# A change to a kernel

A Trainium2 kernel in raw Bass. Each change is traced through the code before it is run; then its result is given, and at the end why.

## The inputs

From the reference program:

~~~python
kernel_name = 'mk_perceiver_d1_seqx_r8_d2a0ea'
~~~

The reference program's inputs, by name, type and shape:

~~~text
x: float32 [128, 32, 128]
ctx_768: float32 [128, 257, 96]
L0_xattn_Wq: float32 [128, 1024]
L0_xattn_Wk: float32 [96, 1024]
L0_xattn_Wv: float32 [96, 1024]
L0_xattn_Wo: float32 [1024, 128]
L0_xattn_bo: float32 [128]
L0_attn_mix_k: float32 [1, 1, 128]
L0_attn_mix_v: float32 [1, 1, 128]
L0_attn_mix_r: float32 [1, 1, 128]
L0_attn_W_key: float32 [128, 128]
L0_attn_W_value: float32 [128, 128]
L0_attn_W_receptance: float32 [128, 128]
L0_attn_W_output: float32 [128, 128]
L0_attn_time_decay: float32 [16]
L0_attn_time_first: float32 [16]
L0_ffn_Wr: float32 [8, 128]
L0_ffn_br: float32 [8]
L0_ffn_W1: float32 [8, 512, 128]
L0_ffn_b1: float32 [8, 512]
L0_ffn_W2: float32 [8, 128, 512]
L0_ffn_b2: float32 [8, 128]
~~~

## The kernel

This version passes the check below. Parts that the changes do not touch are left out, as marked.

~~~python
from contextlib import ExitStack
import concourse.bass as bass
from concourse import mybir
ALU = mybir.AluOpType
ACT = mybir.ActivationFunctionType
AX = mybir.AxisListType
F32 = mybir.dt.float32
F16 = mybir.dt.float16
I32 = mybir.dt.int32
U32 = mybir.dt.uint32
P = 128
EPS = 1e-5
FMAX = 3.4028234663852886e38
def wait(eng, sem, value):
    if isinstance(value, int) and value <= 0:
        return
    eng.wait_ge(sem, value)
class Chain:
    def __init__(self, eng, sem):
        self.eng, self.sem, self.base, self.count = eng, sem, 0, 0
    def at(self, base):
        self.base, self.count = base, 0
    def link(self, ins):
        self.count += 1
        ins.then_inc(self.sem, 1)
        self.eng.wait_ge(self.sem, self.base + self.count)
    def mark(self, ins):
        self.count += 1
        ins.then_inc(self.sem, 1)
def perceiver_layer_kernel(nc, x, ctx, ctxT, WqT, WkT, WvT, Wo, bo, mixT, W4T, WrT, br, W1T, b1T_d, W2T, b2, out):
    B, N, C = x.shape
    _, M, CC = ctx.shape
    HD = WqT.shape[0]
    H = 16
    D = HD // H
    SCALE = float(D) ** -0.5
    TOK = B * N
    G = TOK // P
    GB = P // N
    QT = H * N // P
    Q = H * N
    MC = M // P
    LAST = M - 1
    assert M == MC * P + 1 and Q == 512
    NP2 = 2
    CH = 8
    CT = G // CH
    SEQ = CT * GB
    T = CT * P
    E = WrT.shape[1]
    FF = W1T.shape[2]
    FC = FF // P
    HS = C // H
    R3 = 3
    MG = 2
    MS = MG * GB
    MT = MG * P
    MCH = G // MG
    LR = R3 * QT
    RW = C + 3
    NT = G + E
    UN = 4
    PK = 8
    NK = NT // PK
    FAR = 1 << 20
    top = ExitStack()
    def sb(name, shape, dt=F32):
        return top.enter_context(nc.sbuf_tensor(name, shape, dt))
    def sem(name):
        return top.enter_context(nc.semaphore(name))
    with top:
        bank = [top.enter_context(nc.psum_tensor(f"bank{i}", [P, 512], F32)) for i in range(8)]
        R = sb("R", [P, G, RW])
        X = R[:, :, 0:C]
        identf = sb("identf", [P, P])
# ... lines 76 to 92 left out
        NQ = 4
        GQ = G // NQ
# ... lines 95 to 161 left out
        s_cTh = sem("s_cTh")
        s_z = [sem(f"s_z{i}") for i in range(NP2)]
        s_cT = sem("s_cT")
        s_q = sem("s_q")
        s_qh = sem("s_qh")
        s_ql = sem("s_ql")
        s_S = sem("s_S")
        s_nmax = sem("s_nmax")
        s_exp = sem("s_exp")
        s_rs = sem("s_rs")
        s_pn = sem("s_pn")
        s_ehi = sem("s_ehi")
        s_elo = sem("s_elo")
        s_left = sem("s_left")
        s_L12 = sem("s_L12")
        s_T = sem("s_T")
        s_Th = sem("s_Th")
        s_Tl = sem("s_Tl")
        s_PV = sem("s_PV")
        s_Oh = sem("s_Oh")
        s_Ol = sem("s_Ol")
        s_y = sem("s_y")
        s_res = sem("s_res")
        s_w2 = sem("s_w2")
        s_tab = sem("s_tab")
        s_texp = sem("s_texp")
        s_tdve = sem("s_tdve")
        s_m = {n: sem("m_" + n) for n in ("w", "zero", "stat", "mv", "rs", "rs2", "xd", "xn", "xT", "xc", "k", "v", "r", "ek", "er", "er1", "sum",
                                          "esum", "dx", "mdx", "xm", "ekv", "fab", "cs", "st", "scl", "sst", "dn", "num", "dm",
                                          "rec", "o", "y", "res", "stat3")}
        s_w3 = sem("s_w3")
        s_w3r = [sem(f"s_w3r{h}") for h in range(4)]
        s_w3h = sem("s_w3h")
# ... lines 195 to 207 left out
        s_store = [sem(f"s_store{u}") for u in range(4)]
        s_t = {n: sem("t_" + n) for n in ("xn", "xT", "xh", "xl", "h", "hr", "hh", "hl", "y", "yb", "out")}
        block = top.enter_context(nc.Block())
        arena = ExitStack()
        def asb(name, shape, dt=F32):
            return arena.enter_context(nc.sbuf_tensor(name, shape, dt))
        x1h = asb("x1h", [P, TOK], F16)
        x1l = asb("x1l", [P, TOK], F16)
        bob = asb("bob", [P, C])
        Ahi = asb("Ahi", [P, H, CC], F16)
        Alo = asb("Alo", [P, H, CC], F16)
        Bhi = asb("Bhi", [CC, H, C], F16)
        Blo = asb("Blo", [CC, H, C], F16)
        raw = asb("raw", [P, NP2, GB, MC, CC])
        NC8 = NP2 * GB
        chi = asb("chi", [P, NC8, MC, CC], F16)
        clo = asb("clo", [P, NC8, MC, CC], F16)
        c256 = asb("c256", [P, CC])
        c256h = asb("c256h", [P, CC], F16)
        c256l = asb("c256l", [P, CC], F16)
        rawT = asb("rawT", [CC, NP2, GB, M])
        Z = asb("Z", [P, NP2, GB, QT, CC], F16)
        MP = M + 1
        cT = asb("cT", [CC, 4, 2, MP], F16)
        qh = asb("qh", [CC, NP2, GB, Q], F16)
        ql = asb("ql", [CC, NP2, GB, Q], F16)
        nmax = asb("nmax", [P, NP2, QT])
        sums = asb("sums", [P, NP2, QT])
        rsum = asb("rsum", [P, NP2, QT])
        Pe = asb("Pe", [P, NP2, QT, M])
        Pn = asb("Pn", [P, NP2, QT, M])
        e12p = asb("e12p", [P, NP2, P], F16)
        Th = asb("Th", [P, NP2, MC, Q], F16)
        Tl = asb("Tl", [P, NP2, MC, Q], F16)
        L12 = asb("L12", [P, NP2, P], F16)
        Oh = asb("Oh", [CC, NP2, H, P], F16)
        Ol = asb("Ol", [CC, NP2, H, P], F16)
        warena = ExitStack()
        wqT = warena.enter_context(nc.sbuf_tensor("wqT", [P, H // 2, P], F32))
        wkT = warena.enter_context(nc.sbuf_tensor("wkT", [P, H // 2, CC], F32))
        wvT = warena.enter_context(nc.sbuf_tensor("wvT", [P, H // 2, CC], F32))
        wo_r = warena.enter_context(nc.sbuf_tensor("wo_r", [P, H // 2, C], F32))
        warena.close()
        arena.close()
        late = ExitStack()
        def lsb(name, shape, dt=F32):
            return late.enter_context(nc.sbuf_tensor(name, shape, dt))
        w1r = lsb("w1r", [P, E, FF])
        w2fr = lsb("w2fr", [P, E, FF])
# ... lines 257 to 279 left out
        before = lsb("before", [P, G, E])
# ... lines 281 to 297 left out
        hh = lsb("hh", [P, UN, FC, P], F16)
        hl = lsb("hl", [P, UN, FC, P], F16)
        yb = lsb("yb", [P, UN, C + 1])
        yout = lsb("yout", [P, UN, C])
# ... lines 302 to 304 left out
        zdram = nc.dram_tensor("last_rows", [R3, B, CC], F16, kind="Internal").ap()
        SB = (0, 1, 2, 0)
        xt_dram = x.rearrange("(g b) n c -> (b n) g c", b=GB)
        out_rows = out.rearrange("b n c -> (b n) c")
        sorted_rows = nc.dram_tensor("sorted_rows", [NT * P, RW], F32, kind="Internal").ap()
        ctx_main = ctx[:, 0:MC * P, :].rearrange("b (p s) c -> p b s c", s=MC)
        def heads(buf, k):
            return buf[:, :, :].rearrange("p (q two) c -> p two q c", two=2)[:, k % 2, 4 * (k // 2):4 * (k // 2) + 4, :]
        def where(it, j):
            return 8 * it + j, 2 * it + j // GB, j % GB, (j // GB) % NP2
        def pe_scores(n, par, b, s4, tiles):
            wait(nc.tensor, s_cTh, n + 1)
            wait(nc.tensor, s_cT, n + 1)
            for t in tiles:
                wait(nc.tensor, s_exp, QT * n + 1 if t == 3 else QT * (n - 1) + (t or 3) + 1)
                for k, (w, c) in enumerate(((qh, 0), (qh, 1), (ql, 0))):
                    last = nc.tensor.matmul(bank[SB[t]][:, 0:M], w[:, par, b, t * P:(t + 1) * P],
                                            cT[:, s4, c, 0:M], start=(k == 0), stop=(k == 2))
                last.then_inc(s_S, 1)
        QB = (0, 1, 2, 3)
        def pe_q(k, c, tok, b=3, free=None):
            wait(nc.tensor, s_ql, k if free is None else free)
            for hh in range(QT):
                h = QT * c + hh
                for k, (w, a) in enumerate(((Ahi, x1h), (Ahi, x1l), (Alo, x1h))):
                    last = nc.tensor.matmul(bank[b][0:CC, hh * P:(hh + 1) * P], w[:, h, :], a[:, tok],
                                            start=(k == 0), stop=(k == 2))
            last.then_inc(s_q, 1)
        def pe_pv(n, par, s8, gp, b, pairs):
            wait(nc.tensor, s_Ol, n)
            k = 0
            for w, p, s in ((chi, Th, s_Th), (clo, Th, None), (chi, Tl, s_Tl)):
                for c in range(MC):
                    if s is not None:
                        wait(nc.tensor, s, MC * n + c + 1)
                    nc.tensor.matmul(bank[6][0:CC, :], w[:, s8, c, :], p[:, par, c, :], start=(k == 0), stop=False)
                    k += 1
            wait(nc.tensor, s_L12, n + 1)
            if b == 0:
                wait(nc.tensor, s_z[gp], 16 * QT * pairs)
            for t in range(QT):
                last = nc.tensor.matmul(bank[6][0:CC, t * P:(t + 1) * P], Z[:, gp, b, t, :], L12[:, par, :],
                                        start=False, stop=(t == QT - 1))
            last.then_inc(s_PV, 1)
        def pe_y(n, part, par):
            wait(nc.tensor, s_res, n - 5)
            if n_static(n) == 5:
                wait(nc.tensor, s_abl, 8)
            for h in range(part * QT, part * QT + QT):
                for k, (o, w) in enumerate(((Oh, Bhi), (Oh, Blo), (Ol, Bhi))):
                    last = nc.tensor.matmul(bank[7][:, 512 - C:512], o[:, par, h, :], w[:, h, :],
                                            start=(h == part * QT and k == 0), stop=(h == part * QT + QT - 1 and k == 2))
            last.then_inc(s_y, 1)
        def pe_probsT(n, par, c):
            wait(nc.tensor, s_Tl, MC * (n - 1) + c + 1)
            for t in range(QT):
                last = nc.tensor.transpose(bank[4 + c][:, t * P:(t + 1) * P], Pn[:, par, t, c * P:(c + 1) * P],
                                           identf[:, :])
            last.then_inc(s_T, 1)
        def n_static(n):
            return n if isinstance(n, int) else None
        def exists(n, last=B):
            return not isinstance(n, int) or 0 <= n < last
        def pe_step(it, j):
            n, g, jj, gp = where(it, j)
            if exists(n + 1):
                if (j + 1) % GB == 0:
                    wait(nc.tensor, s_ql, n + 5)
                pe_scores(n + 1, ((j + 1) // GB) % NP2, (j + 1) % GB, (j + 1) % 4, (0, 1, 2))
            if exists(n + 5):
                pe_mix_free(it, j)
                pe_q(n + 5, (j + 1) % GB, bass.ds(P * (g + 1 + (jj + 1) // GB), P))
            if exists(n + 1):
                pe_scores(n + 1, ((j + 1) // GB) % NP2, (j + 1) % GB, (j + 1) % 4, (3,))
            if exists(n - 1):
                pe_pv(n - 1, (j - 1) % NP2, (j - 1) % NC8, ((j - 1) // GB) % NP2, (j - 1) % GB,
                      it + 1 + (j - 1) // NC8)
            if exists(n - 5):
                if jj == 1:
                    wait(nc.tensor, s_Ol, GB * g)
                wait(nc.tensor, s_L12, n if n_static(n) is None else min(n, B))
                pe_y(n, (jj + 3) % GB, gp if jj == 0 else 1 - gp)
            if exists(n):
                wait(nc.tensor, s_elo, n + 1)
                wait(nc.tensor, s_L12, n)
                nc.tensor.transpose(bankh[7][:, 0:P], e12p[:, n_par(j), :], ident[:, :]).then_inc(s_left, 1)
                wait(nc.tensor, s_pn, n + 1)
                pe_probsT(n, n_par(j), 0)
            pe_mix(it, j, n)
            pe_early(n)
            if exists(n):
                pe_probsT(n, n_par(j), 1)
        def chunk(it, back):
            c = it - back
            return c if exists(c, MCH) else None
        UNIT = {4: 1, 6: 2, 8: 3, 10: 4, 12: 5, 14: 6, 20: 7}
        def pe_early(n):
            n = n_static(n)
            if n is not None and -1 <= n < 3:
                k = n + 1
                wait(nc.tensor, s_ql, n + 6)
                wait(nc.tensor, s_wvo, 32)
                for a in range(4):
                    lo, pair = (k % 2) * D, k // 2 * 4 + a
                    last = nc.tensor.matmul(bank[3][0:CC, a * C:(a + 1) * C], wvT[lo:lo + D, pair, :],
                                            wo_r[lo:lo + D, pair, :], start=True, stop=True)
                last.then_inc(s_ab, 1)
            if n in UNIT:
                wait(nc.tensor, s_ql, n + 6)
                wait(nc.tensor, s_xn1, UNIT[n] + 1)
                pe_norm_T(UNIT[n] % 2, 3, s_x1T)
        def act_early(n):
            n = n_static(n)
            if n is not None and -1 <= n < 3:
                k = n + 1
                wait(nc.scalar, s_ab, 5 + k)
                nc.scalar.activation(heads(Bhi, k), bank[3][0:CC, :].rearrange("p (a c) -> p a c", a=4), ACT.Copy)\
                    .then_inc(s_abh, 1)
            if n in UNIT:
# ... lines 424 to 432 left out
        def act_x1h(u):
            wait(nc.scalar, s_x1T, u + 1)
            nc.scalar.activation(x1h[:, T * u:T * (u + 1)], bank[3][:, :], ACT.Copy).then_inc(s_x1h, 1)
        def dve_x1l(u):
            wait(nc.vector, s_x1h, u + 1)
            nc.vector.tensor_tensor(x1l[:, T * u:T * (u + 1)], bank[3][:, :], x1h[:, T * u:T * (u + 1)],
                                    ALU.subtract).then_inc(s_x1l, 1)
        def dve_moments1(groups):
            for k in groups:
                if k % GQ == 0:
                    nc.vector.wait_ge(s_x[k // GQ], 16)
                nc.vector.bn_stats(stats[:, k, :], X[:, k, :]).then_inc(s_ln, 1)
            for k in groups:
                nc.vector.wait_ge(s_ln, k + 1)
                nc.vector.bn_aggr(mv1[:, k, :], stats[:, k, :]).then_inc(s_mv1, 1)
        def dve_norm1(u):
            wait(nc.vector, s_x1T, u - 1)
            wait(nc.vector, s_rst1, u // 2 + 1)
            for t in range(CT):
                k = CT * u + t
                last = nc.vector.tensor_scalar(xn[:, u % 2, t, :], X[:, k, :], mv1[:, k, 0:1], rst1[:, k:k + 1],
                                               ALU.subtract, ALU.mult)
            last.then_inc(s_xn1, 1)
# ... lines 456 to 482 left out
        def dve_early_end(n):
            n = n_static(n)
            if n is not None and -1 <= n < 3:
                k = n + 1
                wait(nc.vector, s_abh, 5 + k)
                nc.vector.tensor_tensor(heads(Blo, k), bank[3][0:CC, :].rearrange("p (a c) -> p a c", a=4),
                                        heads(Bhi, k), ALU.subtract).then_inc(s_abl, 1)
            if n in UNIT:
                dve_x1l(UNIT[n])
# ... lines 492 to 509 left out
        def pool_bo(u):
            wait(nc.gpsimd, s_bob, 16)
            wait(nc.gpsimd, s_xn1, u + 1)
            xc = X[:, CT * u:CT * (u + 1), :]
            nc.gpsimd.tensor_tensor(xc, xc, bob[:, :].unsqueeze(1).broadcast_to([P, CT, C]), ALU.add).then_inc(s_bo, 1)
        def pool_early(n):
            n = n_static(n)
            if n in (2, 6, 10):
                pool_rstd1({2: 1, 6: 2, 10: 3}[n])
            if n in UNIT:
                pool_bo(UNIT[n])
            if n == 3:
                pool_tables()
        def pool_tables():
            nc.gpsimd.iota(tt[:, :], pattern=[[1, N + 1]], base=0, channel_multiplier=0,
                           allow_small_or_imprecise_dtypes=True).then_inc(s_tab, 1)
            nc.gpsimd.memset(onesn[:, :], 1.0).then_inc(s_tab, 1)
            nc.gpsimd.memset(blk[:, :], 1.0).then_inc(s_tab, 1)
# ... lines 528 to 557 left out
        def pe_mix_bank(it, j, n):
            if exists(n + 5):
                wait(nc.tensor, s_ql, n + 6)
            else:
                wait(nc.tensor, s_ql, B)
                pe_mix_free(it, j)
        def pe_mix(it, j, n):
            if j == -1 and chunk(it, 2) is not None:
                c = it - 2
                pe_mix_bank(it, j, n)
                wait(nc.tensor, s_m["xn"], c + 1)
                for t in range(MG):
                    last = nc.tensor.transpose(bank[3][:, t * P:(t + 1) * P], xn2[:, t, :], identf[:, :])
                last.then_inc(s_m["xT"], 1)
            if j == 0 and chunk(it, 2) is not None:
                c = it - 2
                pe_mix_bank(it, j, n)
                wait(nc.tensor, s_m["xc"], c + 1)
                if n_static(it) == 2:
                    wait(nc.tensor, s_m["w"], 2)
                    wait(nc.tensor, s_tab, 5)
                    wait(nc.tensor, s_w2, 32)
                nc.tensor.matmul(bank[3][:, 0:MT], wka[:, :], xT33[:, :, 1:N + 1], start=True, stop=False)
                nc.tensor.matmul(bank[3][:, 0:MT], wkb[:, :], xT33[:, :, 0:N], start=False, stop=True)\
                    .then_inc(s_m["k"], 1)
            if j == 5 and chunk(it, 3) is not None:
                c = it - 3
                pe_mix_bank(it, j, n)
                wait(nc.tensor, s_m["o"], c + 1)
                for t in range(MG):
                    last = nc.tensor.matmul(bank[3][:, t * P:(t + 1) * P], oT[:, t * P:(t + 1) * P],
                                            w2T[:, 3, :], start=True, stop=True)
                last.then_inc(s_m["y"], 1)
            if j == 1 and chunk(it, 2) is not None:
                c = it - 2
                pe_mix_bank(it, j, n)
                wait(nc.tensor, s_m["ek"], c + 1)
                nc.tensor.matmul(bank[3][:, 0:MT], blk[:, :], ek[:, :], start=True, stop=True).then_inc(s_m["sum"], 1)
            if j == 2 and chunk(it, 2) is not None:
                c = it - 2
                pe_mix_bank(it, j, n)
                wait(nc.tensor, s_m["xm"], c + 1)
                nc.tensor.matmul(bank[3][:, 0:MT], w2T[:, 1, :], xm[:, 0, :], start=True, stop=True).then_inc(s_m["v"], 1)
            if j == 3 and chunk(it, 2) is not None:
                c = it - 2
                pe_mix_bank(it, j, n)
                wait(nc.tensor, s_m["xm"], c + 1)
                nc.tensor.matmul(bank[3][:, 0:MT], w2T[:, 2, :], xm[:, 1, :], start=True, stop=True).then_inc(s_m["r"], 1)
        def n_par(j):
            return j % NP2
        def act_step(it, j):
            n, g, jj, gp = where(it, j)
            if exists(n - 1):
                wait(nc.scalar, s_PV, n - 2)
                for c in range(MC):
                    wait(nc.scalar, s_T, MC * (n - 1) + c + 1)
                    nc.scalar.activation(Th[:, n_par(j - 1), c, :], bank[4 + c][:, :], ACT.Copy).then_inc(s_Th, 1)
            for t in range(QT):
                if t == 2 and exists(n + 4):
                    if (j + 4) % GB == 0:
                        wait(nc.scalar, s_ctxT[((j + 4) // GB) % NP2],
                             16 * (it + 1 + ((j + 4) // GB - ((j + 4) // GB) % NP2) // NP2))
                    act_cT(n + 4, (j + 4) % 4, ((j + 4) // GB) % NP2, (j + 4) % GB)
                if exists(n + 1):
                    if t == 0:
                        wait(nc.scalar, s_elo, n)
                    wait(nc.scalar, s_nmax, QT * (n + 1) + t + 1)
                    nc.scalar.activation(Pe[:, n_par(j + 1), t, :], bank[SB[t]][:, 0:M], ACT.Exp,
                                         bias=nmax[:, n_par(j + 1), t:t + 1],
                                         accum_out=sums[:, n_par(j + 1), t:t + 1]).then_inc(s_exp, 1)
                if t == 2 and exists(n + 5):
                    act_q(n + 5, (gp + 1 + (jj + 1) // GB) % NP2, (j + 1) % GB)
            if exists(n - 1):
                if (j - 1) % GB == 0:
                    wait(nc.scalar, s_y, GB * (g - 1))
                wait(nc.scalar, s_PV, n)
                nc.scalar.activation(Oh[:, ((j - 1) // GB) % NP2, :, ((j - 1) % GB) * N:((j - 1) % GB + 1) * N],
                                     bank[6][0:CC, :].rearrange("p (h t) -> p h t", h=H), ACT.Copy).then_inc(s_Oh, 1)
            act_mix(it, j)
            act_early(n)
        def act_cT(n, s4, par, b):
            wait(nc.scalar, s_S, QT * (n - 3))
            nc.scalar.activation(cT[:, s4, 0, 0:M], rawT[:, par, b, :], ACT.Copy).then_inc(s_cTh, 1)
        def act_mix(it, j):
            if j == -1 and chunk(it, 2) is not None:
# ... lines 643 to 645 left out
                wait(nc.scalar, s_m["xT"], c + 1)
                nc.scalar.activation(xT33[:, :, 1:N + 1], time(bank[3][:, 0:MT]), ACT.Copy).then_inc(s_m["xc"], 1)
            if j == 0 and chunk(it, 2) is not None:
                c = it - 2
# ... lines 650 to 652 left out
            if j == 1 and chunk(it, 2) is not None:
# ... lines 654 to 656 left out
                wait(nc.scalar, s_m["sum"], c + 1)
                nc.scalar.activation(esum[:, :], bank[3][:, 0:MT], ACT.Copy).then_inc(s_m["esum"], 1)
            if j == 3 and chunk(it, 2) is not None:
                c = it - 2
# ... lines 661 to 664 left out
                wait(nc.scalar, s_m["er"], c + 1)
                nc.scalar.activation(er1[:, :], er[:, :], ACT.Copy, bias=1.0).then_inc(s_m["er1"], 1)
        def q_view(buf, par, c):
            return buf[:, par, :, c * P:(c + 1) * P].rearrange("p b (h t) -> p h b t", h=QT)
        def act_q(k, par, c, b=3):
            wait(nc.scalar, s_q, k + 1)
            wait(nc.scalar, s_S, QT * (k - c) - QT * GB)
            nc.scalar.activation(q_view(qh, par, c), bank[b][0:CC, :].rearrange("p (h b t) -> p h b t", h=QT, b=GB),
                                 ACT.Copy).then_inc(s_qh, 1)
        def dve_q(k, par, c, b=3):
            wait(nc.vector, s_qh, k + 1)
            nc.vector.tensor_tensor(q_view(ql, par, c), bank[b][0:CC, :].rearrange("p (h b t) -> p h b t", h=QT, b=GB),
                                    q_view(qh, par, c), ALU.subtract).then_inc(s_ql, 1)
        def dve_step(it, j):
            n, g, jj, gp = where(it, j)
            for kind, t in (("max", 0), ("max", 1), ("low", 0), ("max", 2), ("low", 1), ("max", 3)):
                if kind == "low" and exists(n - 1):
                    wait(nc.vector, s_Th, MC * (n - 1) + t + 1)
                    nc.vector.tensor_tensor(Tl[:, n_par(j - 1), t, :], bank[4 + t][:, :], Th[:, n_par(j - 1), t, :],
                                            ALU.subtract).then_inc(s_Tl, 1)
                if t == 3:
                    dve_stat_waits(it, j, n, g, jj)
                if kind == "max" and exists(n + 1):
                    wait(nc.vector, s_S, QT * (n + 1) + t + 1)
                    nc.vector.tensor_reduce(nmax[:, n_par(j + 1), t:t + 1], bank[SB[t]][:, 0:M], AX.X, ALU.max,
                                            negate=True).then_inc(s_nmax, 1)
            dve_stat(it, j, g, jj, gp)
            dve_mix_a(it, j)
            if jj == 1 and exists(g - 2, G):
                wait(nc.vector, s_m["stat"], g - 1)
            if exists(n + 5):
                dve_q(n + 5, (gp + 1 + (jj + 1) // GB) % NP2, (j + 1) % GB)
            if jj == 1 and exists(g - 2, G):
                nc.vector.bn_aggr(mv[:, gp, :], stats2[:, gp, :]).then_inc(s_m["mv"], 1)
            dve_mix_b(it, j)
            dve_early(n)
            if exists(n + 1):
                wait(nc.vector, s_exp, QT * (n + 2))
                wait(nc.vector, s_pn, n)
                nc.vector.reciprocal(rsum[:, n_par(j + 1), :], sums[:, n_par(j + 1), :]).then_inc(s_rs, 1)
            dve_mix_c(it, j)
            if exists(n):
                wait(nc.vector, s_left, n + 1)
                wait(nc.vector, s_PV, n - 1)
                nc.vector.tensor_copy(L12[:, n_par(j), :], bankh[7][:, 0:P]).then_inc(s_L12, 1)
            if exists(n - 5):
                wait(nc.vector, s_y, n - 4)
                tile = X[:, bass.ds(g - (2 if jj == 0 else 1), 1), :].rearrange("p o c -> p (o c)")
                nc.vector.tensor_tensor(tile, tile, bank[7][:, 512 - C:512], ALU.add).then_inc(s_res, 1)
            if exists(n - 1):
                wait(nc.vector, s_Oh, n)
                sl = (slice(None), ((j - 1) // GB) % NP2, slice(None), slice(((j - 1) % GB) * N, ((j - 1) % GB + 1) * N))
                nc.vector.tensor_tensor(Ol[sl], bank[6][0:CC, :].rearrange("p (h t) -> p h t", h=H), Oh[sl],
                                        ALU.subtract).then_inc(s_Ol, 1)
            dve_mix_end(it, j)
            dve_early_end(n)
        def dve_stat_waits(it, j, n, g, jj):
            if jj == 1 and exists(g - 2, G):
                wait(nc.vector, s_res, GB * (g - 1))
                wait(nc.vector, s_m["mv"], g - 3)
                wait(nc.vector, s_m["xd"], it - 1)
            if j == 6 and chunk(it, 3) is not None:
                wait(nc.vector, s_m["res"], it - 2)
        def dve_stat(it, j, g, jj, gp):
            if jj == 1 and exists(g - 2, G):
                nc.vector.bn_stats(stats2[:, gp, :],
                                   X[:, bass.ds(g - 2, 1), :].rearrange("p o c -> p (o c)")).then_inc(s_m["stat"], 1)
            if j == 6 and chunk(it, 3) is not None:
                c = it - 3
                for t in range(MG):
                    nc.vector.bn_stats(stats[:, bass.ds(MG * c + t, 1), :].rearrange("p o s -> p (o s)"),
                                       X[:, bass.ds(MG * c + t, 1), :].rearrange("p o c -> p (o c)")).then_inc(s_m["stat3"], 1)
        def dve_scans(c, k, half):
            wait(nc.vector, s_m["st"], 2 * c - 1 + k)
            wait(nc.vector, s_m["fab"], 2 * c + 1 + k)
            for b in range(half * MS // 2, (half + 1) * MS // 2):
                last = nc.vector.tensor_tensor_scan(cs[:, 1 - k, b, 1:N + 1], onesn[:, :],
                                                    fab[:, 1 - k, b * N:(b + 1) * N], 0.0, ALU.mult, ALU.add)
            last.then_inc(s_m["cs"], 1)
        def dve_state(c, k):
            wait(nc.vector, s_m["sst"], 2 * c)
            wait(nc.vector, s_m["st"], 2 * c + 1 + k)
            nc.vector.tensor_scalar(scl[:, 1 - k, :], sraw[:, 1 - k, :], -FMAX, FMAX, ALU.max, ALU.min)\
                .then_inc(s_m["scl"], 1)
            wait(nc.vector, s_m["scl"], 2 * c + 1 + k)
            nc.vector.scalar_tensor_tensor(sst[:, 1 - k, :], sraw[:, 1 - k, :], FMAX, scl[:, 1 - k, :],
                                           ALU.is_le, ALU.mult).then_inc(s_m["sst"], 1)
        def dve_mix_a(it, j):
            if j in (3, 4) and chunk(it, 2) is not None:
                dve_scans(it - 2, j - 3, 0)
            if j in (5, 6) and chunk(it, 2) is not None:
                dve_state(it - 2, j - 5)
            if j == -1 and chunk(it, 3) is not None:
                c = it - 3
                wait(nc.vector, s_m["dm"], c)
                wait(nc.vector, s_m["esum"], c + 1)
                wait(nc.vector, s_m["sst"], 2 * c + 1)
                nc.vector.scalar_tensor_tensor(den[:, :], esum[:, :], nlw[:, 1:2], sst[:, 1, :], ALU.mult, ALU.add)\
                    .then_inc(s_m["dn"], 1)
# ... lines 764 to 777 left out
        def dve_mix_c(it, j):
            if j == 0 and chunk(it, 3) is not None:
                c = it - 3
                wait(nc.vector, s_m["o"], c)
                wait(nc.vector, s_m["dm"], c + 1)
                nc.vector.reciprocal(rec[:, :], denm[:, :]).then_inc(s_m["rec"], 1)
        def dve_mix_end(it, j):
# ... lines 785 to 790 left out
            if j == 2 and chunk(it, 2) is not None:
# ... lines 792 to 796 left out
                nc.vector.tensor_tensor(ekv[:, :], ek[:, :], bank[3][:, 0:MT], ALU.mult).then_inc(s_m["ekv"], 1)
        def pool_prep(n, s8, par, b):
            wait(nc.gpsimd, s_PV, n - 7)
            nc.gpsimd.tensor_tensor(chi[:, s8, :, :], raw[:, par, b, :, :],
                                    one[:, 0:1].unsqueeze(2).broadcast_to([P, MC, CC]), ALU.mult)\
                .then_inc(s_chi, 1)
            wait(nc.gpsimd, s_chi, n + 1)
            nc.gpsimd.tensor_tensor(clo[:, s8, :, :], raw[:, par, b, :, :], chi[:, s8, :, :], ALU.subtract)\
                .then_inc(s_clo, 1)
        def pool_cT(n, s4, par, b):
            wait(nc.gpsimd, s_cTh, n + 1)
            nc.gpsimd.tensor_tensor(cT[:, s4, 1, 0:M], rawT[:, par, b, :], cT[:, s4, 0, 0:M], ALU.subtract)\
                .then_inc(s_cT, 1)
        def pool_step(it, j):
            n, g, jj, gp = where(it, j)
            if exists(n + 1):
                wait(nc.gpsimd, s_rs, n + 2)
                wait(nc.gpsimd, s_T, MC * n)
                par = n_par(j + 1)
                nc.gpsimd.tensor_tensor(Pn[:, par, :, :], Pe[:, par, :, :],
                                        rsum[:, par, :].unsqueeze(2).broadcast_to([P, QT, M]), ALU.mult)\
                    .then_inc(s_pn, 1)
                wait(nc.gpsimd, s_pn, n + 2)
                wait(nc.gpsimd, s_left, n)
                lastcol = Pn[:, par, :, LAST:M].rearrange("p t o -> p (t o)")
                e12 = e12p[:, par, 0:LR].rearrange("p (r t) -> p r t", t=QT)
                nc.gpsimd.tensor_tensor(e12[:, 0:R3:2, :], lastcol.unsqueeze(1).broadcast_to([P, 2, QT]),
                                        one[:, 0:1].unsqueeze(2).broadcast_to([P, 2, QT]), ALU.mult).then_inc(s_ehi, 1)
                wait(nc.gpsimd, s_ehi, n + 2)
                nc.gpsimd.tensor_tensor(e12[:, 1, :], lastcol, e12[:, 0, :], ALU.subtract).then_inc(s_elo, 1)
            if exists(n + 4):
                if (j + 4) % GB == 0:
                    wait(nc.gpsimd, s_ctx[((j + 4) // GB) % NP2], 16 * (it + 1 + ((j + 4) // GB - ((j + 4) // GB) % NP2) // NP2))
                pool_prep(n + 4, (j + 4) % NC8, ((j + 4) // GB) % NP2, (j + 4) % GB)
                if (j + 4) % GB == 0:
                    wait(nc.gpsimd, s_ctxT[((j + 4) // GB) % NP2],
# ... lines 833 to 836 left out
        def pool_mix(it, j):
# ... lines 838 to 855 left out
            if j == 6 and chunk(it, 1) is not None:
                c = it - 1
                nc.gpsimd.tensor_tensor(xd[:, :, :], X[:, bass.ds(MG * c, MG), :],
                                        mv[:, :, 0:1].broadcast_to([P, MG, C]), ALU.subtract).then_inc(s_m["xd"], 1)
                wait(nc.gpsimd, s_m["rs2"], c + 1)
                wait(nc.gpsimd, s_m["xd"], c + 1)
# ... lines 862 to 902 left out
        LIT = B // 8
        def pipeline(eng, step):
            for i in range(4):
                for j in range(-1, 7):
                    step(i, j)
            with eng.Fori(4, LIT - 1) as it:
                for j in range(-1, 7):
                    step(it, j)
            for j in range(-1, 7):
                step(LIT - 1, j)
            for j in range(-1, 5):
                step(LIT, j)
        def drain_mix(step):
            for j in range(5, 7):
                step(LIT, j)
            for j in range(-1, 7):
                step(LIT + 1, j)
            for j in range(-1, 7):
                step(LIT + 2, j)
        def time(a):
            return a.rearrange("p (s n) -> p s n", n=N)
        def over_seqs(a):
            return a.unsqueeze(1).broadcast_to([P, MS, N])
        def over_tiles(eng, step, routed=True):
            packs, experts = {}, {}
            def expert(s):
                q, digit = divmod(s, PK)
                if q not in packs:
                    packs[q] = eng.value_load(pk[0:1, q:q + 1], min_val=0, max_val=E ** PK - 1)
                if s not in experts:
                    experts[s] = (packs[q] // E ** digit) % E
                return experts[s]
            for it in range(NT // UN + 2):
                for u in range(1 - UN, 1):
                    step(it, u, lambda v: expert(UN * it + v))
        def dve_var(chain):
            chain.mark(nc.vector.tensor_tensor(tmpv[:, :], stats[:, :, 1], stats[:, :, 4], ALU.add))
            chain.mark(nc.vector.tensor_tensor(std[:, :], stats[:, :, 1], stats[:, :, 4], ALU.subtract))
            chain.link(nc.vector.tensor_tensor(rst[:, :], stats[:, :, 2], stats[:, :, 5], ALU.add))
            chain.mark(nc.vector.tensor_scalar(mean[:, :], tmpv[:, :], 0.5, None, ALU.mult))
            chain.link(nc.vector.scalar_tensor_tensor(varp[:, :], std[:, :], 0.25, std[:, :], ALU.mult, ALU.mult))
            chain.link(nc.vector.tensor_scalar(tmpv[:, :], rst[:, :], 1.0 / C, EPS, ALU.mult, ALU.add))
        def dve_rstd(chain):
            nc.vector.tensor_tensor(varp[:, :], varp[:, :], tmpv[:, :], ALU.add).then_inc(s_var, 1)
            nc.vector.wait_ge(s_var, 1)
            nc.vector.wait_ge(s_std, 1)
            chain.link(nc.vector.reciprocal(rst[:, :], std[:, :]))
            chain.link(nc.vector.tensor_tensor(tmpv[:, :], rst[:, :], rst[:, :], ALU.mult))
            chain.link(nc.vector.tensor_tensor(tmpv[:, :], tmpv[:, :], varp[:, :], ALU.mult))
            chain.link(nc.vector.tensor_scalar(tmpv[:, :], tmpv[:, :], -0.5, 1.5, ALU.mult, ALU.add))
            chain.link(nc.vector.tensor_tensor(rst[:, :], rst[:, :], tmpv[:, :], ALU.mult))
        def act_std():
            nc.scalar.wait_ge(s_var, 1)
            nc.scalar.activation(std[:, :], varp[:, :], ACT.Sqrt).then_inc(s_std, 1)
        def dve_norm(i, par, s):
            for t in range(CT):
                k = CT * i + t
                last = nc.vector.tensor_scalar(xn[:, par, t, :], X[:, bass.ds(k, 1), :].rearrange("p o c -> p (o c)"),
                                               mean[:, bass.ds(k, 1)],
                                               rst[:, bass.ds(k, 1)], ALU.subtract, ALU.mult)
            last.then_inc(s, 1)
        def pe_norm_T(par, b, s):
            for t in range(CT):
                last = nc.tensor.transpose(bank[b][:, t * P:(t + 1) * P], xn[:, par, t, :], identf[:, :])
            last.then_inc(s, 1)
        @block.sync
        def _(sp):
            GX = G // NQ
            def load_x(i):
                sp.dma_start(X[:, GX * i:GX * (i + 1), :], xt_dram[:, GX * i:GX * (i + 1), :]).then_inc(s_x[i], 16)
            def load_ctx(g, par):
                b0 = GB * g
                wait(sp, s_clo, GB * (g - 1))
                wait(sp, s_cT, GB * (g - 1))
                sp.dma_start(rawT[:, par, :, :], ctxT[bass.ds(b0, GB), :, :].rearrange("b c m -> c b m"))\
                    .then_inc(s_ctxT[par], 16)
                sp.dma_start(raw[:, par, :, 0:MC, :], ctx_main[:, bass.ds(b0, GB), :, :]).then_inc(s_ctx[par], 16)
            def load_z(g, par):
                wait(sp, s_PV, GB * (g - 1))
                for t in range(QT):
                    sp.dma_start(Z[t:LR:QT, par, :, t, :], zdram[:, bass.ds(GB * g, GB), :]).then_inc(s_z[par], 16)
# ... lines 984 to 986 left out
            sp.dma_start(c256[:, :], ctx[:, LAST, :]).then_inc(s_c256, 16)
            load_ctx(0, 0)
            load_ctx(1, 1)
            sp.dma_start(bob[:, :], bo.rearrange("(o c) -> o c", o=1).broadcast_to([P, C])).then_inc(s_bob, 16)
            sp.dma_start(wvT[:, :, :], WvT.rearrange("(a p) c -> p a c", p=P)).then_inc(s_wvo, 16)
            sp.dma_start(wo_r[:, :, :], Wo.rearrange("(a p) c -> p a c", p=P)).then_inc(s_wvo, 16)
            sp.wait_ge(s_ch, 2)
            for r, part in enumerate((c256h, c256h, c256l)):
                sp.dma_start(zdram[r], part[:, :]).then_inc(s_zd, 16)
            for i in range(1, NQ):
                load_x(i)
            sp.dma_start(w2T[:, :, :], W4T).then_inc(s_w2, 16)
            sp.dma_start(mix[:, :], mixT).then_inc(s_w2, 16)
            sp.wait_ge(s_zd, 16 * R3)
            sp.wait_ge(s_raw0, 2)
            load_z(0, 0)
            load_z(1, 1)
            with sp.Fori(1, G // 2) as i:
                for par in range(NP2):
                    load_ctx(2 * i + par, par)
                    load_z(2 * i + par, par)
            sp.wait_ge(s_res, GB * G)
            sp.dma_start(wrT[:, :], WrT).then_inc(s_small, 16)
            sp.dma_start(b1T[:, :], b1T_d).then_inc(s_small, 16)
            sp.dma_start(brb[:, :], br.rearrange("(o e) -> o e", o=1).broadcast_to([P, E])).then_inc(s_w3, 16)
            sp.dma_start(b2b[:, :, 0:C], b2.rearrange("(o e) d -> o e d", o=1).broadcast_to([P, E, C])).then_inc(s_w3, 16)
            sp.wait_ge(s_ftab, 8)
            sp.dma_start(sorted_rows.rearrange("(t p) c -> p t c", p=P),
                         fill[:, :].unsqueeze(1).broadcast_to([P, NT, RW])).then_inc(s_fill, 16)
            for h in range(4):
                e2 = slice(E // 4 * h, E // 4 * (h + 1))
                sp.dma_start(w1r[:, e2, :], W1T[:, e2, :]).then_inc(s_w3r[h], 16)
                sp.dma_start(w2fr[:, e2, :], W2T[:, e2, :]).then_inc(s_w3r[h], 16)
            sp.wait_ge(s_sorted, 16 * G)
            def load_tile(s, u):
                wait(sp, s_t["xn"], s - UN + 1)
                wait(sp, s_t["yb"], s - UN + 1)
                sp.dma_start(xs[:, u, :], sorted_rows[bass.ds(P * s, P), :]).then_inc(s_xs[u], 16)
            for u in range(UN):
                load_tile(u, u)
            with sp.Fori(1, NT // UN) as i:
                for u in range(UN):
                    load_tile(UN * i + u, u)
# ... lines 1030 to 1032 left out
        def _(pool):
            nc.gpsimd.memset(identf[:, :], 0.0).then_inc(s_id, 1)
            nc.gpsimd.memset(one[:, :], 1.0).then_inc(s_id, 1)
            pool.wait_ge(s_id, 2)
            nc.gpsimd.affine_select(out=identf[:, :], in_=identf[:, :], compare_op=ALU.not_equal, fill=1.0,
                                    base=0, pattern=[[-1, P]], channel_multiplier=1).then_inc(s_const, 1)
            for i, value in enumerate((EPS, -0.5, 1.5)):
                nc.gpsimd.memset(consts[:, i, :], value).then_inc(s_m["zero"], 1)
            pool.wait_ge(s_const, 1)
            nc.gpsimd.tensor_copy(ident[:, :], identf[:, :]).then_inc(s_const, 1)
            nc.gpsimd.memset(e12p[:, :, :], 0.0).then_inc(s_raw0, 1)
            pool.wait_ge(s_m["zero"], 3)
# ... lines 1045 to 1048 left out
            pool.wait_ge(s_ch, 1)
            nc.gpsimd.tensor_tensor(c256l[:, :], c256[:, :], c256h[:, :], ALU.subtract).then_inc(s_ch, 1)
            nc.gpsimd.memset(Z[:, :, :, :, :], 0.0).then_inc(s_raw0, 1)
            for b in range(GB - 1):
# ... lines 1053 to 1060 left out
            nc.gpsimd.iota(desc[:, :], pattern=[[-1, E]], base=E, channel_multiplier=0,
                           allow_small_or_imprecise_dtypes=True).then_inc(s_m["zero"], 1)
            nc.gpsimd.memset(tri[:, :], 1.0).then_inc(s_ftab, 1)
            nc.gpsimd.memset(onesh[:, :], 1.0).then_inc(s_ftab, 1)
# ... lines 1065 to 1067 left out
            nc.gpsimd.iota(kk[:, :, :], pattern=[[0, E], [P, G]], base=0, channel_multiplier=0,
                           allow_small_or_imprecise_dtypes=True).then_inc(s_ftab, 1)
            nc.gpsimd.iota(ti[:, :, :], pattern=[[1, NT], [0, E]], base=0, channel_multiplier=0,
                           allow_small_or_imprecise_dtypes=True).then_inc(s_ftab, 1)
            pool.wait_ge(s_ftab, 7)
            nc.gpsimd.iota(fill[:, C:C + 1], pattern=[[1, 1]], base=FAR, channel_multiplier=1,
                           allow_small_or_imprecise_dtypes=True).then_inc(s_ftab, 1)
            nc.gpsimd.iota(R[:, :, C], pattern=[[P, G]], base=0, channel_multiplier=1,
                           allow_small_or_imprecise_dtypes=True).then_inc(s_ftab, 1)
            pool.wait_ge(s_ftab, 9)
            nc.gpsimd.affine_select(out=tri[:, :], in_=tri[:, :], compare_op=ALU.is_gt, fill=0.0, base=0,
# ... lines 1079 to 1106 left out
        def _(act):
# ... lines 1108 to 1120 left out
            for i in range(CH):
                act.wait_ge(s_f["xT"], i + 1)
                wait(act, s_f["rt"], i - 1)
                nc.scalar.activation(x3T[:, i % 2, :], bank[4 * (i % 2)][:, :], ACT.Copy).then_inc(s_f["xc"], 1)
            for k in range(2 * E):
                dst, src = ((W1h, w1r), (W2h, w2fr))[k % 2]
                act.wait_ge(s_w3r[k // 4], 32)
                nc.scalar.activation(dst[:, k // 2, :], src[:, k // 2, :], ACT.Copy).then_inc(s_w3h, 1)
            act.wait_ge(s_te, 1)
            act.wait_ge(s_f["lg"], CH)
            def act_tile(it, u, expert):
                s = UN * it + u
                if exists(s, NT):
                    v = u % 2
                    e = expert(u)
                    wait(act, s_t["hl"], s - 1)
                    wait(act, s_t["h"], s + 1)
                    act.wait_ge(s_small, 32)
# ... lines 1139 to 1142 left out
                if exists(s + 2, NT):
                    wait(act, s_t["h"], s + 1)
                    wait(act, s_t["xT"], s + 3)
                    nc.scalar.activation(xsh[:, u % 2, :], bank[u % 2][:, 0:P], ACT.Copy).then_inc(s_t["xh"], 1)
                if exists(s, NT):
                    wait(act, s_t["y"], s - 3)
                    wait(act, s_t["hr"], s + 1)
                    nc.scalar.activation(hh[:, u % UN, :, :], hr[:, u % 2, :, :], ACT.Copy).then_inc(s_t["hh"], 1)
            over_tiles(act, act_tile)
        def pe_warm(count):
            for _ in range(count):
                nc.tensor.matmul(bank[2][:, 0:P], identf[:, :], identf[:, :], start=True, stop=True)
        @block.tensor
        def _(pe):
# ... lines 1157 to 1191 left out
            for k, m in enumerate((tri, onesh)):
                nc.tensor.matmul(bank[2 + k][:, 0:G * E], m[:, :], hot[:, :, :].rearrange("p g e -> p (g e)"),
                                 start=True, stop=True).then_inc(s_cnt, 1)
            pe.wait_ge(s_f["lg"], CH)
            pe.wait_ge(s_te, 1)
            def pe_tile(it, u, expert):
# ... lines 1198 to 1210 left out
                if exists(s + 2, NT):
                    wait(pe, s_t["xn"], s + 3)
                    wait(pe, s_t["xl"], s + 1)
                    nc.tensor.transpose(bank[v][:, 0:P], xsn[:, v, :], identf[:, :]).then_inc(s_t["xT"], 1)
                if exists(s - 2, NT):
                    e = expert(u - 2)
                    wait(pe, s_t["hl"], s - 1)
                    wait(pe, s_t["out"], s - 3)
                    pe.wait_ge(s_w3l, 2 * E)
# ... lines 1220 to 1227 left out
        def _(dve):
            dve_moments1(range(GQ))
            for k in range(4):
                dve.wait_ge(s_abh, k + 1)
                nc.vector.scalar_tensor_tensor(heads(Alo, k), bank[4 + k][:, 0:4 * CC].rearrange("p (a c) -> p a c", a=4),
                                               SCALE, heads(Ahi, k), ALU.mult, ALU.subtract).then_inc(s_abl, 1)
                if k == 0:
                    dve_norm1(0)
# ... lines 1236 to 1303 left out
            def dve_tile(it, u, expert):
# ... lines 1305 to 1311 left out
                if exists(s + 3, NT):
# ... lines 1313 to 1315 left out
                    nc.vector.tensor_scalar(xsn[:, v, :], xs[:, w, 0:C], xs[:, w, C + 1:C + 2], xs[:, w, C + 2:C + 3],
                                            ALU.subtract, ALU.mult).then_inc(s_t["xn"], 1)
                if exists(s, NT):
                    wait(dve, s_t["y"], s - 3)
                    wait(dve, s_t["hh"], s + 1)
                    nc.vector.tensor_tensor(hl[:, u % UN, :, :], hr[:, u % 2, :, :], hh[:, u % UN, :, :], ALU.subtract)\
                        .then_inc(s_t["hl"], 1)
                if exists(s - 2, NT):
                    v, w = u % 2, (u - 2) % UN
# ... lines 1325 to 1331 left out
_OUTS = [((128, 32, 128), 'float32')]
def kernel(**inputs):
# ... lines 1334 to 1339 left out
    B, M, CC = ctx.shape
    C = given['x'].shape[2]
    main = ctx[:, :M - 1].reshape(B, (M - 1) // 2, 2, CC).transpose(0, 3, 2, 1).reshape(B, CC, M - 1)
    w1, w2 = given['L0_ffn_W1'], given['L0_ffn_W2']
    E, FF, _ = w1.shape
    FC = FF // C
# ... lines 1346 to 1358 left out
    for i, a in enumerate(laid):
        a = _np.ascontiguousarray(a)
        arrays[f"in_{i}_dram"] = a
        args.append(nc.dram_tensor(f"in_{i}_dram", a.shape, _mybir.dt.from_np(a.dtype), kind="ExternalInput").ap())
    for i, (shape, dtype) in enumerate(_OUTS):
        dt = _mybir.dt.from_np(_np.dtype(dtype))
        args.append(nc.dram_tensor(f"out_{i}_dram", shape, dt, kind="ExternalOutput").ap())
# ... lines 1366 to 1369 left out
~~~

## The check

Each version is built for the chip and then run in the instruction-level simulator with its race detector on. The run must end, and the outputs must be finite and agree with the reference within bounds. A version can fail by a data race, a semaphore race, a deadlock, NaN or inf, wrong values, a read of memory that it has not written, or a refusal by the build. The simulator fills memory that was never written with NaN and refuses most reads of bytes that still belong to an earlier tile. The race detector takes semaphore waits and drains, with what follows from them, as order. Queue order serves between TensorE's matmuls and transposes, except in the row-tile case below; on another engine it does not order a compute instruction's write after an earlier compute instruction's read, whatever the distance. It also counts as data races, when nothing orders them, two engines on one PSUM bank and 32-partition quadrant, reads included; two matmuls from different row tiles of one tiling mode into one bank and quadrant; and two Pool instructions in which different Q7 cores both read or both write the same 16 partitions, the cores being counted from each operand's start partition. A wait on an engine's compute instruction covers its earlier compute instructions. Most reads of SBUF or PSUM bytes last written under another tensor's name are refused, padding included.

## Change 1, to the kernel above

~~~diff
--- before.py
+++ after.py
@@ -174,9 +174,10 @@
         s_elo = sem("s_elo")
         s_left = sem("s_left")
         s_L12 = sem("s_L12")
-        s_T = sem("s_T")
-        s_Th = sem("s_Th")
-        s_Tl = sem("s_Tl")
+        s_T = [[sem(f"s_T{par}{h}") for h in range(2)] for par in range(NP2)]
+        s_go = sem("s_go")
+        s_Ph = sem("s_Ph")
+        s_Pl = sem("s_Pl")
         s_PV = sem("s_PV")
         s_Oh = sem("s_Oh")
         s_Ol = sem("s_Ol")
@@ -237,8 +238,8 @@
         Pe = asb("Pe", [P, NP2, QT, M])
         Pn = asb("Pn", [P, NP2, QT, M])
         e12p = asb("e12p", [P, NP2, P], F16)
-        Th = asb("Th", [P, NP2, MC, Q], F16)
-        Tl = asb("Tl", [P, NP2, MC, Q], F16)
+        PHL = asb("PHL", [P, NP2, 2, 2, 2, MC * P], F16)
+        PT = asb("PT", [P, NP2, 2, 2 * 2 * MC, P], F16)
         L12 = asb("L12", [P, NP2, P], F16)
         Oh = asb("Oh", [CC, NP2, H, P], F16)
         Ol = asb("Ol", [CC, NP2, H, P], F16)
@@ -330,14 +331,15 @@
                     last = nc.tensor.matmul(bank[b][0:CC, hh * P:(hh + 1) * P], w[:, h, :], a[:, tok],
                                             start=(k == 0), stop=(k == 2))
             last.then_inc(s_q, 1)
-        def pe_pv(n, par, s8, gp, b, pairs):
+        def pe_pv(n, par, s8, gp, b, pairs, turns):
             wait(nc.tensor, s_Ol, n)
             k = 0
-            for w, p, s in ((chi, Th, s_Th), (clo, Th, None), (chi, Tl, s_Tl)):
+            for h in range(2):
+                wait(nc.tensor, s_T[par][h], 16 * turns)
+            for w, hl in ((chi, 0), (clo, 0), (chi, 1)):
                 for c in range(MC):
-                    if s is not None:
-                        wait(nc.tensor, s, MC * n + c + 1)
-                    nc.tensor.matmul(bank[6][0:CC, :], w[:, s8, c, :], p[:, par, c, :], start=(k == 0), stop=False)
+                    p = PT[:, par, :, :, :].rearrange("p h (l t c) r -> p h l t c r", l=2, t=2)
+                    nc.tensor.matmul(bank[6][0:CC, :], w[:, s8, c, :], p[:, :, hl, :, c, :], start=(k == 0), stop=False)
                     k += 1
             wait(nc.tensor, s_L12, n + 1)
             if b == 0:
@@ -355,12 +357,6 @@
                     last = nc.tensor.matmul(bank[7][:, 512 - C:512], o[:, par, h, :], w[:, h, :],
                                             start=(h == part * QT and k == 0), stop=(h == part * QT + QT - 1 and k == 2))
             last.then_inc(s_y, 1)
-        def pe_probsT(n, par, c):
-            wait(nc.tensor, s_Tl, MC * (n - 1) + c + 1)
-            for t in range(QT):
-                last = nc.tensor.transpose(bank[4 + c][:, t * P:(t + 1) * P], Pn[:, par, t, c * P:(c + 1) * P],
-                                           identf[:, :])
-            last.then_inc(s_T, 1)
         def n_static(n):
             return n if isinstance(n, int) else None
         def exists(n, last=B):
@@ -378,7 +374,7 @@
                 pe_scores(n + 1, ((j + 1) // GB) % NP2, (j + 1) % GB, (j + 1) % 4, (3,))
             if exists(n - 1):
                 pe_pv(n - 1, (j - 1) % NP2, (j - 1) % NC8, ((j - 1) // GB) % NP2, (j - 1) % GB,
-                      it + 1 + (j - 1) // NC8)
+                      it + 1 + (j - 1) // NC8, 4 * it + (j - 1) // 2 + 1)
             if exists(n - 5):
                 if jj == 1:
                     wait(nc.tensor, s_Ol, GB * g)
@@ -388,12 +384,8 @@
                 wait(nc.tensor, s_elo, n + 1)
                 wait(nc.tensor, s_L12, n)
                 nc.tensor.transpose(bankh[7][:, 0:P], e12p[:, n_par(j), :], ident[:, :]).then_inc(s_left, 1)
-                wait(nc.tensor, s_pn, n + 1)
-                pe_probsT(n, n_par(j), 0)
             pe_mix(it, j, n)
             pe_early(n)
-            if exists(n):
-                pe_probsT(n, n_par(j), 1)
         def chunk(it, back):
             c = it - back
             return c if exists(c, MCH) else None
@@ -607,11 +599,13 @@
             return j % NP2
         def act_step(it, j):
             n, g, jj, gp = where(it, j)
-            if exists(n - 1):
-                wait(nc.scalar, s_PV, n - 2)
-                for c in range(MC):
-                    wait(nc.scalar, s_T, MC * (n - 1) + c + 1)
-                    nc.scalar.activation(Th[:, n_par(j - 1), c, :], bank[4 + c][:, :], ACT.Copy).then_inc(s_Th, 1)
+            if exists(n):
+                for h in range(2):
+                    wait(nc.scalar, s_T[n_par(j)][h], 16 * (4 * it + j // 2))
+                wait(nc.scalar, s_pn, n + 1)
+                for h in range(2):
+                    nc.scalar.activation(PHL[:, n_par(j), h, 0, :, :], Pn[:, n_par(j), 2 * h:2 * h + 2, 0:MC * P], ACT.Copy)\
+                        .then_inc(s_Ph, 1)
             for t in range(QT):
                 if t == 2 and exists(n + 4):
                     if (j + 4) % GB == 0:
@@ -678,10 +672,10 @@
         def dve_step(it, j):
             n, g, jj, gp = where(it, j)
             for kind, t in (("max", 0), ("max", 1), ("low", 0), ("max", 2), ("low", 1), ("max", 3)):
-                if kind == "low" and exists(n - 1):
-                    wait(nc.vector, s_Th, MC * (n - 1) + t + 1)
-                    nc.vector.tensor_tensor(Tl[:, n_par(j - 1), t, :], bank[4 + t][:, :], Th[:, n_par(j - 1), t, :],
-                                            ALU.subtract).then_inc(s_Tl, 1)
+                if kind == "low" and exists(n):
+                    wait(nc.vector, s_Ph, 2 * n + t + 1)
+                    nc.vector.tensor_tensor(PHL[:, n_par(j), t, 1, :, :], Pn[:, n_par(j), 2 * t:2 * t + 2, 0:MC * P],
+                                            PHL[:, n_par(j), t, 0, :, :], ALU.subtract).then_inc(s_Pl, 1)
                 if t == 3:
                     dve_stat_waits(it, j, n, g, jj)
                 if kind == "max" and exists(n + 1):
@@ -811,7 +805,7 @@
             n, g, jj, gp = where(it, j)
             if exists(n + 1):
                 wait(nc.gpsimd, s_rs, n + 2)
-                wait(nc.gpsimd, s_T, MC * n)
+                wait(nc.gpsimd, s_Pl, 2 * n)
                 par = n_par(j + 1)
                 nc.gpsimd.tensor_tensor(Pn[:, par, :, :], Pe[:, par, :, :],
                                         rsum[:, par, :].unsqueeze(2).broadcast_to([P, QT, M]), ALU.mult)\
@@ -1001,10 +995,20 @@
             sp.wait_ge(s_raw0, 2)
             load_z(0, 0)
             load_z(1, 1)
-            with sp.Fori(1, G // 2) as i:
-                for par in range(NP2):
-                    load_ctx(2 * i + par, par)
-                    load_z(2 * i + par, par)
+            def sp_step(it, j):
+                n, g, jj, gp = where(it, j)
+                if exists(n):
+                    wait(sp, s_PV, n - 1)
+                    for h in range(2):
+                        wait(sp, s_Pl, 2 * n + h + 1)
+                        sp.sem_inc(s_go)
+                        sp.dma_start(PT[:, n_par(j), h, :, :], PHL[:, n_par(j), h, :, :, :], transpose=True)\
+                            .then_inc(s_T[n_par(j)][h], 16)
+                if jj == 0 and exists(g + 2, G) and (n_static(n) is None or g >= 0):
+                    load_ctx(g + 2, gp)
+                if jj == 1 and exists(g + 1, G) and (n_static(n) is None or g >= 1):
+                    load_z(g + 1, 1 - gp)
+            pipeline(sp, sp_step)
             sp.wait_ge(s_res, GB * G)
             sp.dma_start(wrT[:, :], WrT).then_inc(s_small, 16)
             sp.dma_start(b1T[:, :], b1T_d).then_inc(s_small, 16)
~~~

### Trace

**Step 1. Hunks in order.**
- Semaphores: `s_T`, `s_Th`, `s_Tl` become `s_T[par][h]` (four), `s_go`, `s_Ph`, `s_Pl`.
- Buffers: `Th`/`Tl` are replaced by `PHL` (f16 hi/lo, untransposed) and `PT` (transposed).
- `pe_pv`: a `turns` argument, waits on `s_T[par][h]`, and a moving operand taken from `PT`.
- `pe_probsT`, its calls and the PE waits on `s_pn` and `s_Tl` go. Banks 4 and 5 go idle in the pipeline.
- `act_step`: casts `Pn` of n to PHL-hi. The waits on `s_PV` n-2 and the PE-driven `s_T` go.
- `dve_step`: subtracts in SBUF for n into PHL-lo.
- `pool_step`: waits `s_Pl` at 2n before writing `Pn`.
- SP: the group loop becomes `sp_step` under `pipeline`, with transposing DMAs, `load_ctx(g + 2)` and `load_z(g + 1)`.

**Step 2. Constants and space.** The output is (128, 32, 128), so B=128, N=32, C=128. Then GB=4, G=32, QT=4, LIT=16, M=257, MC=2. `Th` and `Tl` took 4096 B each per partition. `PHL` has 2·2·2·2·256 = 4096 elements, 8192 B, and `PT` has 2·2·8·128 = 4096 elements, 8192 B. Growth is 8 KiB. Base and late sizes are partly left out, so no total can be formed. Semaphores rise by four.

**Step 3. Does the transposed layout match the old one?** The source `PHL[:, par, h, :, :, :]` is 1024 contiguous f16 elements ordered l, t, key. Its 128-column block k is l·4 + t·2 + c. The destination `PT[:, par, h, k, r]` receives key c·128+p of row r in block k. `pe_pv` splits the eight blocks as `(l t c)` and picks `p[:, :, hl, :, c, :]`, which is [128, 2, 2, 128] ordered h, t, r. Old tile index t was 0..3, and 2h+t gives the same order over 512 columns. The three products chi·hi, clo·hi, chi·lo are kept. The strides 1024, 256, 1 all lie along the partition, so this is a legal moving operand. The layout matches, provided the DMA fills blocks in that order.

**Step 4. Is the transposing DMA legal?** The Trainium skill's DMA page asks for HWDGE, an SBUF destination, a 2-byte dtype, partitions in multiples of 16 and 32-byte alignment. SP issues it, the data is F16 and there are 128 partitions. Odd-looking arena buffers are 8224 B (`rawT`, `Pe`, `Pn`) and 4128 B (`cT`), all multiples of 32, and `nmax`, `sums`, `rsum` are 32 B each. Half-slots are 2048 B. Printed predecessors keep alignment. The source has more dimensions than the destination; whether the builder folds them is not shown, and this remains a residual risk. All printed transposes are issued on SP, so the two-stream corruption rule is not triggered.

**Step 5. Counts on `s_T`.** Earlier DMAs of one parity before n number n//2. ACT waits `16 * (4 * it + j // 2)`. At n=0 it is 0; at n=2, 16; at (5,-1), n=39, it is 16·19, and 39//2=19. For (16,-1), n=127, it is 16·63. PE for m=n-1 waits (m//2)+1 turns: m=0 at j=1 gives 1; at (5,-1), m=38 gives 20+(-1)+1=20, right; m=127 at (16,0) gives 64-1+1=64, right. Parities `(j-1)%2` agree, since 8·it is even.

**Step 6. Could two DMAs in flight share one semaphore?** DMA n follows `s_Pl` 2n+h+1. That DVE instruction waited `s_Ph` 2n+t+1, and the ACT cast waited both halves of n-2. So DMA n-2 has fully landed before DMA n is issued. PE's wait for n-2 is also ordered before DMA n, because SP waits `s_PV` n-1, which follows PV(n-2). No semaphore race.

**Step 7. Reuse of PHL and PT.** PHL-hi(n) overwrites n-2 after its DMA completion. PHL-lo inherits that through `s_Ph`. PT(n) overwrites PT(n-2), read by PV(n-2); `wait(sp, s_PV, n - 1)` closes it. The DMA reads both the ACT and DVE parts: DVE is direct through `s_Pl`, ACT through the chain. PE reads only after full increments.

**Step 8. Pn.** Pool step n writes Pn(n+1) over Pn(n-1). `s_Pl` 2n means DVE's two subtractions of n-1 are done, and each followed its ACT cast. PE no longer reads `Pn`. The new readers wait: ACT on `s_pn` n+1, DVE through `s_Ph`. At the first trip n=0 needs pn 1, written in step -1. Closed.

**Step 9. Do removed waits uncover anything else?** PE still waits `s_elo` and `s_L12` before the `e12p` transpose. ACT's old `s_PV` n-2 guarded `Th` alone among printed writes: `Oh` waits `s_y` and `s_PV`, `Pe` waits `s_elo` n, `cT` and `qh` wait `s_S`. `xT33` waits `s_m["xT"]`, an increment PE makes after its previous k matmul. Pool still has `s_left` n for `e12p` and `s_PV` n-3 for `chi`. DVE's new `s_Ph` wait fires at the start of ACT step n, giving the same coverage of ACT step n-1 as the old `s_Th`. Several `act_mix`, `dve_mix_b` and `pool_mix` waits are left out, and nothing is guessed there.

**Step 10. Is there a cycle?** ACT step n waits pn(n), which needs DVE's reciprocal in step n-1, which needs the exps of ACT step n-1. DVE low(n) needs ACT's first instructions of step n. SP n needs DVE step n and PV(n-2) in PE step n-1. PE's PV(n) in step n+1 needs SP n. ACT's cast of n+2 needs SP n. Each edge points backward in step order or to an earlier position. Does PE step n+1 block before scores that DVE step n+1 needs first? Its `pe_scores` of tiles 0 to 3 precede `pe_pv`, so no.

**Step 11. Can SP's loads stall the transposes?** `load_ctx(g+2)` at n=4g waits `s_clo` and `s_cT` at 4(g+1). Prep of 4g+3 belongs to Pool step 4g-1, already independent of SP n=4g. The data is needed at step 4g+4. `load_z(g+1)` at n=4g+1 waits `s_PV` 4g, equal to SP's own wait. It is needed by PV(4g+4) in PE step 4g+5. No cycle.

**Step 12. Load coverage.** ctx groups: n=0 gives 2; the dynamic part ends at it=14, j=4, g=29, giving 31; it=15 gives g+2=32, excluded. z groups: g=1 gives 2; it=15, j=1, g=30 gives 31; g=31 is excluded. Parities `gp` and `1 - gp` match. `rawT`/`raw` reuse keeps its old waits and `Z` keeps `s_PV` 4g. Every group loads once.

**Step 13. `s_go` and the tail.** `sem_inc(s_go)` is incremented 256 times and never waited on. SP reaches `s_res` 128 only after transpose 127. Late loads over the arena then follow PV(127), which waited both halves of `s_T`. Pool's late-table guards are partly left out, so the shifted overlay cannot be fully checked.

**Step 14. Weighing.** No printed line fails. The riskiest new access is the DMA overwriting `PT` while PE may still read it, closed by `wait(sp, s_PV, n - 1)`. The remaining doubt is the builder's acceptance of the transpose shapes and the unseen mix guards. The forecast is a pass.

Verdict before the run: it passes the check (chance of passing: 76 in 100).

### Result

The version passed the check. It also gave the right result on a Trainium2 chip.

## Why change 1 passed

A near version failed with a semaphore race:

~~~text
SemaphoreRace: PE (I-5853) waits for semaphore $150 s_T >= 32, which can be met by SP (I-84) (incremented it to 16), SP (I-87) (incremented it to 32) and also by SP (I-87) (incremented it to 32), SP (I-94) (incremented it to 48): on hardware the wait may pass after either.
~~~

From that version to this one:

~~~diff
--- before.py
+++ after.py
@@ -175,5 +175,6 @@
         s_left = sem("s_left")
         s_L12 = sem("s_L12")
-        s_T = sem("s_T")
+        s_T = [[sem(f"s_T{par}{h}") for h in range(2)] for par in range(NP2)]
+        s_go = sem("s_go")
         s_Ph = sem("s_Ph")
         s_Pl = sem("s_Pl")
@@ -331,8 +332,9 @@
                                             start=(k == 0), stop=(k == 2))
             last.then_inc(s_q, 1)
-        def pe_pv(n, par, s8, gp, b, pairs):
+        def pe_pv(n, par, s8, gp, b, pairs, turns):
             wait(nc.tensor, s_Ol, n)
             k = 0
-            wait(nc.tensor, s_T, 32 * (n + 1))
+            for h in range(2):
+                wait(nc.tensor, s_T[par][h], 16 * turns)
             for w, hl in ((chi, 0), (clo, 0), (chi, 1)):
                 for c in range(MC):
@@ -373,5 +375,5 @@
             if exists(n - 1):
                 pe_pv(n - 1, (j - 1) % NP2, (j - 1) % NC8, ((j - 1) // GB) % NP2, (j - 1) % GB,
-                      it + 1 + (j - 1) // NC8)
+                      it + 1 + (j - 1) // NC8, 4 * it + (j - 1) // 2 + 1)
             if exists(n - 5):
                 if jj == 1:
@@ -599,5 +601,6 @@
             n, g, jj, gp = where(it, j)
             if exists(n):
-                wait(nc.scalar, s_T, 32 * (n - 1))
+                for h in range(2):
+                    wait(nc.scalar, s_T[n_par(j)][h], 16 * (4 * it + j // 2))
                 wait(nc.scalar, s_pn, n + 1)
                 for h in range(2):
@@ -999,7 +1002,7 @@
                     for h in range(2):
                         wait(sp, s_Pl, 2 * n + h + 1)
-                        sp.nop()
+                        sp.sem_inc(s_go)
                         sp.dma_start(PT[:, n_par(j), h, :, :], PHL[:, n_par(j), h, :, :, :], transpose=True)\
-                            .then_inc(s_T, 16)
+                            .then_inc(s_T[n_par(j)][h], 16)
                 if jj == 0 and exists(g + 2, G) and (n_static(n) is None or g >= 0):
                     load_ctx(g + 2, gp)
~~~

The place most easily broken is the completion count of the transposing DMAs. The near version put every one of them on one `s_T`, and PE waited `32 * (n + 1)`. Its message names a wait for 32 that I-84 with I-87, or I-87 with I-94, can meet. These are likely tile 0 halves 0 and 1, and tile 1 half 0. SP may issue tile 1 while tile 0 is still in flight, since `wait(sp, s_PV, n - 1)` is 0 there. A transposing DMA's +16 can arrive in parts, so increments from a later one can fill an earlier one's count.

The rule comes from the message and from the Trainium skill's DMA page: a DMA that a wait does not count must not increment its semaphore while a DMA that the wait counts may still be in flight, unless that increment is ordered after the wait.

Here `.then_inc(s_T[n_par(j)][h], 16)` gives tiles n and n+1, and both halves, separate semaphores. Only tiles of one parity share one, n-2 being the nearest before n. DMA n follows `s_Pl` of tile n, which follows `s_Ph`, which follows the ACT wait `16 * (4 * it + j // 2)`, so n-2 has landed in full. PE's own wait for n-2 precedes PV(n-2), and `s_PV` n-1 covers that before DMA n. The counts n//2 for ACT and n//2 + 1 for PE match on every trip recounted.

The trace in hindsight. Step 6 decided it: "DMA n-2 has fully landed before DMA n is issued", with step 5's counts (19 for n=39, 63 for n=127, 64 turns for tile 127) recounted and right. The 8 KiB growth, the 256 increments of `s_go` and the load coverage also recount correctly. The result settles step 2's unformed space total and step 4's doubt about the differing source and destination dimensions. It also settles for this check the left-out mix guards of step 9 and the late-table guards of step 13. Those steps rested on lines not printed. The right result on the chip is one run, and supports the block order of step 3 and the transpose's legality.

To carry over. When a change moves data by DMAs that can be in flight together, check for each wait, through a traced chain, that every DMA on its semaphore that it does not count is issued after that wait or after the DMAs it counts have landed in full, and recount the per-semaphore turns.
